# A change to a kernel

A Trainium2 kernel in raw Bass. Each change is traced through the code before it is run; then its result is given, and at the end why.

## The inputs

From the reference program:

~~~python
kernel_name = 'mk_audio_tower_d1_tok_audfeat512_r4_913191'
~~~

The reference program's inputs, by name, type and shape:

~~~text
x: float32 [16, 32, 750]
L0_tok_W_ve: float32 [128, 32]
L0_tok_b_ve: float32 [128]
L0_tok_W_lin: float32 [128, 128]
L0_tok_b_lin: float32 [128]
L0_attn_wq: float32 [128, 128]
L0_attn_bq: float32 [128]
L0_attn_wk: float32 [128, 128]
L0_attn_bk: float32 [128]
L0_attn_wv: float32 [128, 128]
L0_attn_bv: float32 [128]
L0_attn_wg: float32 [128, 128]
L0_attn_bg: float32 [128]
L0_ffn_Wr: float32 [128, 8]
L0_ffn_W1: float32 [8, 128, 512]
L0_ffn_b1: float32 [8, 512]
L0_ffn_W2: float32 [8, 512, 128]
L0_ffn_b2: float32 [8, 128]
~~~

## The kernel

This version passes the check below. Parts that the changes do not touch are left out, as marked.

~~~python
from contextlib import ExitStack
import numpy as np
import concourse.bass as bass
from concourse import mybir
F32 = mybir.dt.float32
BF16 = mybir.dt.bfloat16
I32 = mybir.dt.int32
U32 = mybir.dt.uint32
ALU = mybir.AluOpType
ACT = mybir.ActivationFunctionType
AX_X = mybir.AxisListType.X
B, CH, T, D = 16, 32, 750, 128
H, DH = 8, 16
C = 125
NC = T // C
HALF = NC // 2
N = B * T
E, F, CAP = 8, 512, 1024
FT = F // 128
G = CAP // 128
TILES = N // C
# ... lines 22 to 30 left out
HOT_PARTS = 3
# ... lines 32 to 36 left out
def item(no):
    return Item(no, no // 2, no % 2)
def early(it, n):
    return it is not None and isinstance(it.no, int) and it.no < n
# ... lines 41 to 44 left out
PER_BLOCK = B // BLOCKS
# ... lines 46 to 53 left out
        own, after, before = 0 <= n < B, n + 1 < B, n >= 1
# ... lines 55 to 132 left out
def program(nc, x, w1, b1, w2, b2, consts, bias_row, out):
# ... lines 134 to 139 left out
    with ExitStack() as ctx:
# ... lines 141 to 144 left out
        def sem(name):
            return ctx.enter_context(nc.semaphore(name))
        cst = sb("cst", [128, consts.shape[1]])
        numbers16 = sb("numbers16", [128, (128 + G) * RUN + TILES], BF16)
        def const(name, rows=128):
            at, n = CONSTS[name]
            return cst[0:rows, at:at + n]
        ident = const("ident")
# ... lines 153 to 221 left out
        read = {u: sem(f"read_{u}") for u in UNITS}
# ... lines 223 to 240 left out
        def chunk(c):
            return slice(c * C, (c + 1) * C)
# ... lines 243 to 254 left out
        def _(sp):
# ... lines 256 to 262 left out
            def load(it):
                j, lo, slot = it // PER_BLOCK, it % PER_BLOCK * CH, it % PER_BLOCK
# ... lines 265 to 277 left out
                for at in (0, 64):
                    sp.dma_start(e_in[slot][at:at + CH, :], s_norm[j % 2][mine, :]).then_inc(e_loaded[slot], 16)
                    if it:
                        sp.dma_start(e_in[slot][at + CH:at + CH + 1, :],
                                     rstd_rows[j % 2][lo:lo + 1, :]).then_inc(e_loaded[slot], 16)
# ... lines 283 to 298 left out
        def _(pe):
            pe.wait_ge(embedding_in, 16 * 2)
            pe.matmul(bank[1][:, 0:CH + 1], const("lin_T"), const("ve"), start=True, stop=True)
            pe.matmul(bank[2][:, 0:E], const("centre"), const("router"), start=True, stop=True).then_inc(setup_pe, 1)
            pe.wait_ge(setup_act, 1)
            pe.matmul(bank[3][:, 0:CH + 1], const("centre"), we_d[:, :], start=True, stop=True).then_inc(setup_pe, 1)
            pe.wait_ge(setup_act, 2)
            centred = wec_d[:, 0:CH].unsqueeze(1).broadcast_to([D, PER_BLOCK, CH])
            for g in range(PER_BLOCK):
                rows = slice(g * CH, (g + 1) * CH)
                pe.matmul(bank[0][rows, 0:128], wec_d[:, 0:CH], centred, start=True, stop=True, skip_group_check=True)
                pe.matmul(bank[0][rows, 128:129], wec_d[:, 0:CH], wec_d[:, CH:CH + 1], start=True, stop=True,
                          skip_group_check=True)
# ... lines 312 to 347 left out
            def values(it, p):
# ... lines 349 to 374 left out
                if j is not None:
                    pe.wait_ge(read["n1"], j + 1)
                    for i in range(2):
                        m = pe.matmul(o[0:C, 2 * D + i * PER_BLOCK:2 * D + (i + 1) * PER_BLOCK],
                                      prod[:, chunk(lower(p) + i)], const("block_mean"), start=True, stop=True,
                                      skip_group_check=True)
# ... lines 381 to 463 left out
            def step(n, own, after, before, last):
# ... lines 465 to 487 left out
                    scores(after, 0)
                    token_units(after, "v", 2)
                if own is not None:
# ... lines 491 to 497 stand in the diff
            act.dma_start(xin[:, 0, :], x_rows[0:128, :]).then_inc(x_in[0], 16)
            for j in range(1, BLOCKS):
                act.dma_start(xin[:, j, :], x_rows[j * 128:(j + 1) * 128, :]).then_inc(x_in[j], 16)
# ... lines 501 to 504 left out
            act.activation(we_d[:, CH:CH + 1], bank[1][:, CH:CH + 1], ACT.Identity, bias=const("lin_bias"))
            act.copy(o_rhs[:, D:D + E], bank[2][:, 0:E]).then_inc(setup_act, 1)
            act.wait_ge(setup_pe, 2)
            act.copy(wec_d[:, :], bank[3][:, 0:CH + 1]).then_inc(setup_act, 1)
# ... lines 509 to 511 left out
            act.activation(b_eps[:, :], bank[2][0:C, 0:1], ACT.Identity, bias=const("eps", C),
                           scale=1.0 / D).then_inc(setup_act, 1)
            act.wait_ge(setup_pe, 4)
            act.copy(h_w[0:CH + 1, :], ps_score[0:CH + 1, 0, 0:D + E])
            act.copy(h_w[64:64 + CH + 1, :], ps_score[64:64 + CH + 1, 0, 0:D + E])
# ... lines 517 to 519 left out
            for at in (0, 64):
                i = act.copy(w_raw[at:at + CH + 1, :, :].rearrange("p k d -> p (k d)"), ps_score[at:at + CH + 1, 1, :])
# ... lines 522 to 577 left out
            def keep_logits(it):
                act.wait_ge(row_done, it + 1)
                act.copy(logits[:, :, it * E:(it + 1) * E], row_sb[it % ROW_BUFS][:, :, D:D + E]).then_inc(logits_kept, 1)
# ... lines 581 to 608 left out
        def _(pool):
# ... lines 610 to 619 left out
            def high_mask(it, p):
# ... lines 621 to 623 left out
                pool.tensor_tensor(scores, scores, const("mask", C)[:, H // 2 * C:].rearrange("p (g i) -> p g i", g=2)
                                   .unsqueeze(2).broadcast_to([C, 2, 2, 2 * C]), ALU.mult).then_inc(high_masked, 1)
# ... lines 626 to 637 left out
            def decay_gate(it):
                pool.wait_ge(read["g1"], it + 1)
                g = gate[it % 2][:, :].rearrange("p (c i) -> p c i", i=C)
                pool.tensor_tensor(g, g, const("gate_decay").unsqueeze(1).broadcast_to([D, NC, C]),
                                   ALU.mult).then_inc(gate_done, 1)
# ... lines 643 to 663 left out
        def _(dve):
# ... lines 665 to 670 left out
            def smooth_diff(j):
# ... lines 672 to 674 left out
                dve.tensor_tensor(diff[:, 1:T], xin[:, j, 1:T], xin[:, j, 0:T - 1], ALU.subtract).then_inc(diff_done, 1)
            def smooth_forward(j):
                dve.wait_ge(diff_done, 2 * j + 2)
                dve.tensor_scalar(last_diff[:, :], diff[:, T - 1:T], 1.0 / ALPHA, None, ALU.mult).then_inc(diff_done, 1)
                if j:
                    dve.wait_ge(smooth_done, j)
                dve.tensor_tensor_scan(fwd[:, :], keep9[:, :], diff[:, :], 0.0, ALU.mult, ALU.add).then_inc(fwd_done, 1)
            def smooth_backward(j):
                dve.wait_ge(diff_done, 2 * j + 3)
                dve.tensor_tensor_scan(bwd[:, ::-1], keep9[:, :], diff[:, ::-1], last_diff[:, 0:1], ALU.mult,
                                       ALU.add).then_inc(bwd_done, 1)
            def smooth_sum(j):
                dve.wait_ge(fwd_done, j + 1)
                dve.wait_ge(bwd_done, j + 1)
                dve.tensor_tensor(smooth[:, j, :], fwd[:, :], bwd[:, :], ALU.add).then_inc(smooth_done, 1)
            def norm_products(j):
# ... lines 691 to 696 left out
                for k in range(2):
                    dve.wait_ge(filled[f"n{k}"], j + 1)
                    dve.scalar_tensor_tensor(prod[:, half_of(k)], bank_of(f"n{k}", j)[:, 0:HALF * C], a_twice[:, 0:1],
                                             smooth[:, j, half_of(k)], ALU.add, ALU.mult).then_inc(read[f"n{k}"], 1)
# ... lines 701 to 705 left out
            def first_roots():
                var = var_tok[:, :, :].rearrange("p c b -> p (c b)")
                dve.wait_ge(rooted, 1)
                dve.reciprocal(root_guess[:, :], root[:, :]).then_inc(root_stepped, 1)
                dve.wait_ge(root_stepped, 1)
                dve.scalar_tensor_tensor(root_step[:, 0, :], root_guess[:, :], -0.5, root_guess[:, :], ALU.mult,
                                         ALU.mult).then_inc(root_stepped, 1)
                dve.wait_ge(root_stepped, 2)
                dve.tensor_tensor(root_step[:, 1, :], root_step[:, 0, :], var, ALU.mult).then_inc(root_stepped, 1)
                dve.wait_ge(root_stepped, 3)
                dve.scalar_tensor_tensor(rstd_tok[:, :, :].rearrange("p c b -> p (c b)"), root_step[:, 1, :], 1.5,
                                         root_guess[:, :], ALU.add, ALU.mult).then_inc(rstd1_done, 1)
# ... lines 718 to 724 left out
            def norm_rows(j):
# ... lines 726 to 728 left out
                for k in range(2):
                    dve.wait_ge(filled[f"r{k}"], j + 1)
                    dve.tensor_tensor(s_norm[j % 2][:, half_of(k)], bank_of(f"r{k}", j)[:, 0:HALF * C],
                                      smooth[:, j, half_of(k)], ALU.mult).then_inc(normed, 1)
            def low_scores(it, p):
# ... lines 734 to 737 left out
                dve.tensor_tensor(prob[no % 2][:, 0:2, :, :],
                                  ps_score[0:C, 0:2, 0:4 * C].rearrange("p g (c i) -> p g c i", c=2),
                                  const("mask", C)[:, 0:H // 2 * C].rearrange("p (g i) -> p g i", g=2)
                                  .unsqueeze(2).broadcast_to([C, 2, 2, 2 * C]), ALU.mult).then_inc(low_masked, 1)
            def gated_out(it, p):
# ... lines 743 to 750 left out
                if j is not None:
# ... lines 752 to 755 left out
                    dve.tensor_scalar(var_tok[:, lower(p):lower(p) + 2, :].rearrange("p c b -> p (c b)"),
                                      o[0:C, 2 * D:2 * D + 2 * PER_BLOCK], b_eps[:, 0:1], None,
                                      ALU.add).then_inc(variances_done, 1)
                dve.tensor_tensor(attn[it % 2][:, pair(p)], o[:, 0:2 * C], gate[it % 2][:, pair(p)],
                                  ALU.mult).then_inc(gated, 1)
            def states(it):
# ... lines 762 to 765 left out
                dve.tensor_tensor(products[:, :, :],
                                  bank_of("s", it)[:, 0:(NC - 1) * 32].rearrange("p (m v) -> p v m", v=32),
                                  const("pair_decay").unsqueeze(2).broadcast_to([D, 32, NC - 1]),
                                  ALU.mult).then_inc(read["s"], 1)
                dve.wait_ge(read["s"], it + 1)
                dve.tensor_tensor_scan(state[:, :, :].rearrange("p v m -> p (v m)"), const("state_decay"),
                                       products[:, :, :].rearrange("p v m -> p (v m)"), 0.0, ALU.mult,
                                       ALU.add).then_inc(state_done, 1)
            def keys(it):
                if it:
                    dve.wait_ge(filled["s"], it)
                for k in range(2):
                    dve.wait_ge(filled[f"t{k}"], it + 1)
                    dve.tensor_tensor(k_tok[:, k * HALF:(k + 1) * HALF, :],
                                      bank_of(f"t{k}", it)[0:C, 0:HALF * D].rearrange("p (c d) -> p c d", d=D),
                                      const("k_decay", C).unsqueeze(1).broadcast_to([C, HALF, D]),
                                      ALU.mult).then_inc(read[f"t{k}"], 1)
# ... lines 783 to 788 left out
            def norm_moments(it):
# ... lines 790 to 796 left out
                dve.tensor_scalar(moments2[:, :, 1], moments2[:, :, 1], EPS, None, ALU.add).then_inc(moments2_step, 1)
# ... lines 798 to 810 left out
            dve.tensor_tensor(a_blk[:, :], bank[0][:, 0:128], const("same_item"), ALU.mult).then_inc(squares_set, 1)
# ... lines 812 to 860 left out
        def s2(name, shape, dt=F32):
            return ctx.enter_context(nc.sbuf_tensor(name, shape, dt))
        lg_rows = s2("lg_rows", [128, T])
        scratch = s2("scratch", [128, T])
# ... lines 865 to 877 stand in the diff
        width = [s2(f"width{k}", [128, 1]) for k in range(2)]
        thresholds = [s2(f"thresholds{k}", [128, 3]) for k in range(2)]
        not_left = s2("not_left", [128, 4])
        counts = s2("counts", [128, 2])
        sign_sums = s2("sign_sums", [128, 2])
        passed = s2("passed", [128, 3])
        steps = s2("steps", [128, 3])
        best = s2("best", [128, 3])
        best_cand = s2("best_cand", [128, 3])
        n_passed = s2("n_passed", [128, 1])
        sure = s2("sure", [128, T])
        band = s2("band", [128, T])
        offsets = s2("offsets", [128, 2])
        sure_rank = s2("sure_rank", [128, T])
        band_rank = s2("band_rank", [128, T])
        place = s2("place", [128, T])
        place_tok = s2("place_tok", [C, E, TILES], I32)
        block_int = s2("block_int", [C, E, TILES], I32)
        slot_int = s2("slot_int", [C, E, TILES], I32)
        block16 = s2("block16", [C, E, TILES], BF16)
        slot16 = s2("slot16", [C, E, TILES], BF16)
        slot_hot = [s2(f"slot_hot{k}", [C, RUNS, 128, RUN], BF16) for k in range(2)]
# ... lines 900 to 917 left out
        banks = [psum(f"bank2_{k}", [128, 512]) for k in range(8)]
        ps_idx, ps_T, ps_H, ps_slot, ps_Y = banks[0], banks[1:3], banks[3:5], banks[5], banks[6:8]
        turned = sem("turned")
        lg_copied = sem("lg_copied")
        dve_step = sem("dve_step")
# ... lines 923 to 927 left out
        exp_sums_done = sem("exp_sums_done")
        sums_spread = sem("sums_spread")
        inverse_done = sem("inverse_done")
# ... lines 931 to 935 left out
        best_step = sem("best_step")
        best_ready = sem("best_ready")
        best_kept = sem("best_kept")
        best_taken = sem("best_taken")
        rows_ranked = sem("rows_ranked")
        offsets_done = sem("offsets_done")
        place_done = sem("place_done")
        place_turned = sem("place_turned")
        split_step = sem("split_step")
        hot_step = sem("hot_step")
        slots_kept = sem("slots_kept")
        hot_done = sem("hot_done")
        idx_ps = sem("idx_ps")
# ... lines 949 to 967 left out
        def final(it, last):
            return last and it.slot == 1
        def parts(it, last):
            if final(it, last):
# ... lines 972 to 982 left out
        def _(sp):
            def load(it):
                one = bass.ds(it.no, 1)
                got = weights_in[it.slot]
                if not early(it, 2):
# ... lines 988 to 990 left out
                if not early(it, 2):
                    sp.wait_ge(y_ps, 2 * (it.no - 1))
                sp.dma_start(w2_sb[it.slot][:, :, :], w2[one].rearrange("a (p t) d -> (a p) t d", t=FT)).then_inc(got, 16)
                if not early(it, 2):
                    sp.wait_ge(y_done, 2 * (it.no - 1))
                sp.dma_start(b2_sb[it.slot][:, :], b2[one].broadcast_to([128, D])).then_inc(got, 16)
            sp.wait_ge(logits_kept, B)
            load(item(0))
            load(item(1))
# ... lines 1000 to 1003 left out
        def _(pe):
            def keep_warm(n, to, width=512):
                for k in range(n):
                    pe.matmul(to[:, 0:width], const("centre"), const("projections")[:, 0:width], start=True, stop=True)
            pe.wait_ge(logits_kept, B)
            for c in range(NC):
                m = pe.transpose(banks[c // HALF][:, chunk(c % HALF)], logits[:, c, :], ident[0:C, 0:C])
# ... lines 1011 to 1024 stand in the diff
                    pe.wait_ge(thresholds_set, r + 1)
                    pe.matmul(banks[5][:, 0:3], const("same_expert"), const("sign_base"), start=True, stop=False,
                              skip_group_check=True)
                    keep_warm(5, banks[7], 128)
                    pe.wait_ge(counted_act, r + 1)
                    pe.matmul(banks[5][:, 1:3], const("same_expert"), sign_sums[:, :], start=False, stop=False,
                              skip_group_check=True)
                    pe.wait_ge(counted_dve, r + 1)
                    pe.matmul(banks[5][:, 0:2], const("same_twice"), counts[:, :], start=False, stop=True,
                              skip_group_check=True).then_inc(totals_done, 1)
                    keep_warm(2, banks[7], 128)
            keep_warm(6, banks[7])
            pe.wait_ge(rows_ranked, 1)
            pe.matmul(banks[4][:, 0:1], const("earlier_row"), sure_rank[:, T - 1:T], start=True, stop=True)
            pe.matmul(banks[4][:, 1:2], const("earlier_row"), band_rank[:, T - 1:T], start=True, stop=False,
                      skip_group_check=True)
            pe.matmul(banks[4][:, 1:2], const("same_expert"), sure_rank[:, T - 1:T], start=False, stop=True,
                      skip_group_check=True).then_inc(offsets_done, 1)
            keep_warm(3, banks[3])
            pe.wait_ge(place_done, 1)
            for c in range(NC):
                m = pe.transpose(banks[6 + c // 4][0:C, (c % 4) * 128:(c % 4 + 1) * 128], place[:, chunk(c)], ident)
# ... lines 1047 to 1069 stand in the diff
                    pe.wait_ge(takenT_done, it.no * 2)
                    for g in range(4):
# ... lines 1072 to 1078 stand in the diff
                    pe.wait_ge(takenT_done, it.no * 2 + k + 1)
                    for f in range(FT):
                        u = k * FT + f
                        pe.wait_ge(hidden_done, it.no * 8 + max(u - 1, 0))
                        pe.matmul(ps_H[u % 2][:, :], w1_sb[it.slot][:, f * 128:(f + 1) * 128],
                                  takenT[:, k * 512:(k + 1) * 512], start=True, stop=True).then_inc(hidden_ps, 1)
                def second_layer(lo, hi, ps):
                    pe.wait_ge(hidden_done, it.no * 8 + 4 + lo // 4 * 4)
                    pe.wait_ge(y_done, it.no * 2)
                    for g in range(lo, hi):
                        for f in range(FT):
                            m = pe.matmul(ps[:, (g - lo) * D:(g - lo + 1) * D], hidden[:, f, g * 128:(g + 1) * 128],
                                          w2_sb[it.slot][:, f, :], start=(f == 0), stop=(f == FT - 1),
                                          skip_group_check=True)
                    m.then_inc(y_ps, 1)
                first, *rest = parts(it, last)
                if not early(it, 1):
                    turn(1)
                first_layer(0)
                if early(it, 1):
                    turn(1)
                second_layer(*first)
                first_layer(1)
                for part in rest:
                    second_layer(*part)
# ... lines 1104 to 1109 stand in the diff
                    act.wait_ge(thresholds_set, r + 1)
                    act.activation(scratch_act[:, :], lg_rows[:, :], ACT.Sign, bias=thresholds[j % 2][:, 2:3], scale=-1.0,
                                   accum_out=sign_sums[:, 1:2])
                    act.activation(scratch_act_part[:, :], lg_rows[:, DVE_PART:T], ACT.Sign, bias=thresholds[j % 2][:, 1:2],
                                   scale=-1.0, accum_out=sign_sums[:, 0:1]).then_inc(counted_act, 1)
            act.wait_ge(top_done, 1)
            act.wait_ge(counted_act, ROUNDS)
            act.activation(scratch_act[:, :], lg_rows[:, :], ACT.Exp, bias=neg_top[:, 0:1],
                           accum_out=exp_sum[:, :]).then_inc(exp_done, 1)
            def normalise(it, k):
                act.wait_ge(taken_in[it.slot][k], it.pair * 64 + 64)
                act.wait_ge(taken_turned, it.no * 2)
                for g in range(4 * k, 4 * k + 4):
                    i = act.activation(takenN[:, g, :], taken[it.slot][:, g, 0:D], ACT.Identity,
                                       bias=taken[it.slot][:, g, MEAN_AT:MEAN_AT + 1],
                                       scale=taken[it.slot][:, g, RSTD_AT:RSTD_AT + 1])
                i.then_inc(taken_normed, 1)
            def weights_of(it, groups=slice(0, G)):
                for half in range(groups.start // 4, groups.stop // 4):
                    act.wait_ge(taken_in[it.slot][half], it.pair * 64 + 64)
                act.wait_ge(weight_done, it.no)
                act.activation(weight_exp[:, groups],
                               taken[it.slot][:, groups, bass.ds(it.no + D, 1)].rearrange("p g a -> p (g a)"),
                               ACT.Exp, bias=neg_top[:, bass.ds(it.no + 1, 1)]
                               ).then_inc(half_weights if groups.stop < G else weight_step, 1)
            def step(it, last):
                def copy_turned(k):
                    act.wait_ge(taken_turned, it.no * 2 + k + 1)
                    act.wait_ge(hidden_ps, it.no * 8)
                    act.copy(takenT[:, k * 512:(k + 1) * 512], ps_T[k][:, :]).then_inc(takenT_done, 1)
                def gelus(k):
                    for f in range(FT):
                        u = k * FT + f
                        act.wait_ge(hidden_ps, it.no * 8 + u + 1)
                        act.activation(hidden[:, f, k * 512:(k + 1) * 512], ps_H[u % 2][:, :], ACT.Gelu,
                                       bias=b1_sb[it.slot][:, f:f + 1]).then_inc(hidden_done, 1)
                if early(it, 1):
                    normalise(it, 0)
# ... lines 1148 to 1153 stand in the diff
                    copy_turned(1)
                gelus(0)
# ... lines 1156 to 1161 stand in the diff
                if not final(it, last):
# ... lines 1163 to 1169 stand in the diff
            last_token = pool.to_reg(N - 1)
            def carry_waits(count):
                pool.wait_ge(carried, count)
                pool.tensor_tensor(carrier[:, :], const("ones")[0:1, 0:1], const("ones")[0:1, 0:1],
                                   ALU.mult).then_inc(carried, 1)
            def take(it):
                pool.wait_ge(idx_done, it.no + 1)
                if not early(it, 2):
                    pool.wait_ge(taken_normed, it.no * 2 - 2)
                    pool.wait_ge(weight_step, it.no - 1)
                carry_waits(0 if early(it, 1) else it.no * 3 - 2)
# ... lines 1181 to 1185 left out
            with pool.Fori(0, ROUNDS // UNROLL) as i:
                for j in range(UNROLL):
                    r = i * UNROLL + j
                    pool.wait_ge(round_step, r * 6 + 6)
                    pool.tensor_tensor(best_cand[:, :], passed[:, :], const("bigs"), ALU.mult).then_inc(best_step, 1)
                    pool.wait_ge(best_step, r * 2 + 1)
                    pool.tensor_tensor(best_cand[:, :], best_cand[:, :], const("bigs"), ALU.subtract).then_inc(best_step, 1)
                    pool.wait_ge(best_step, r * 2 + 2)
                    pool.tensor_tensor(best_cand[:, :], best_cand[:, :], thresholds[j % 2][:, :], ALU.add
                                       ).then_inc(best_ready, 1)
            for k in range(ROW_BUFS):
                pool.wait_ge(rows_out[k], 16 * len(range(k, B, ROW_BUFS)))
                pool.wait_ge(h2_out[k], 16 * len(range(k, B, ROW_BUFS)))
            take(item(0))
            def step(it, last):
                if not final(it, last):
                    after = Item(it.no + 1, it.pair + it.slot, 1 - it.slot)
                    take(after)
                for k, (lo, hi, _) in enumerate(parts(it, last)):
# ... lines 1205 to 1207 left out
                    carry_waits(it.no * 3 + k + (1 if final(it, last) else 2))
                    for g in range(lo, hi):
                        pool.indirect_dma_start(
                            out=out_rows[:, :], out_offset=bass.IndirectOffsetOnAxis(ap=idx_add[it.slot][:, g:g + 1], axis=0),
                            in_=y[it.slot][:, g, :], in_offset=None, bounds_check=last_token, oob_is_err=True,
                            compute_op=ALU.add).then_inc(added[it.slot], 16)
            all_experts(pool, step)
            for k in range(2):
                pool.wait_ge(added[k], E // 2 * 128)
# ... lines 1217 to 1247 stand in the diff
                                                ALU.mult, ALU.add)
            def failed_ones(k):
# ... lines 1250 to 1262 stand in the diff
                    now, narrower = width[j % 2], width[1 - j % 2]
                    dve.wait_ge(thresholds_set, r + 1)
                    dve.tensor_scalar(scratch[:, :], lg_rows[:, :], thresholds[j % 2][:, 0:1], None, ALU.is_lt, ALU.add,
                                      accum_out=counts[:, 0:1])
                    dve.tensor_scalar(scratch_part[:, :], lg_rows[:, 0:DVE_PART], thresholds[j % 2][:, 1:2], None, ALU.is_lt,
                                      ALU.add, accum_out=counts[:, 1:2]).then_inc(counted_dve, 1)
                    dve.scalar_tensor_tensor(low[:, :], n_passed[:, :], width[1 - j % 2][:, 0:1], low[:, :], ALU.mult,
                                             ALU.add).then_inc(round_step, 1)
                    failed_ones(1 - j % 2).then_inc(round_step, 1)
                    dve.wait_ge(round_step, r * 6 + 1)
                    dve.tensor_scalar(narrower[:, :], now[:, :], 0.25, None, ALU.mult).then_inc(round_step, 1)
# ... lines 1274 to 1280 left out
                    dve.tensor_scalar(passed[:, :], banks[5][:, 0:3], float(2 * (N - CAP)), None, ALU.is_le, ALU.add,
                                      accum_out=n_passed[:, :]).then_inc(round_step, 1)
                    dve.wait_ge(round_step, r * 6 + 6)
                    dve.scalar_tensor_tensor(thresholds[1 - j % 2][:, :], n_passed[:, 0:1].broadcast_to([128, 3]),
                                             now[:, 0:1], steps[:, :], ALU.mult, ALU.add).then_inc(thresholds_set, 1)
            failed_ones(1).then_inc(round_step, 1)
            dve.wait_ge(round_step, ROUNDS * 6 + 1)
            tighten().then_inc(dve_step, 1)
            dve.wait_ge(dve_step, 8)
            dve.tensor_scalar(sure[:, :], lg_rows[:, :], not_left[:, 3:4], None, ALU.is_gt).then_inc(dve_step, 1)
# ... lines 1291 to 1293 left out
            dve.tensor_reduce(low[:, :], best[:, :], AX_X, ALU.max).then_inc(best_taken, 1)
            dve.wait_ge(dve_step, 9)
            dve.wait_ge(best_taken, 1)
            dve.scalar_tensor_tensor(band[:, :], lg_rows[:, :], low[:, 0:1], sure[:, :], ALU.is_ge,
                                     ALU.subtract).then_inc(dve_step, 1)
            ones = const("ones")[:, 0:1].broadcast_to([128, T])
            dve.tensor_tensor_scan(sure_rank[:, :], ones, sure[:, :], 0.0, ALU.mult, ALU.add)
            dve.wait_ge(dve_step, 10)
            dve.tensor_tensor_scan(band_rank[:, :], ones, band[:, :], 0.0, ALU.mult, ALU.add).then_inc(rows_ranked, 1)
            dve.wait_ge(offsets_done, 1)
            dve.tensor_copy(offsets[:, :], banks[4][:, 0:2]).then_inc(dve_step, 1)
            dve.wait_ge(dve_step, 11)
            dve.scalar_tensor_tensor(sure_rank[:, :], sure_rank[:, :], offsets[:, 0:1], sure[:, :], ALU.add, ALU.mult)
            dve.scalar_tensor_tensor(band_rank[:, :], band_rank[:, :], offsets[:, 1:2], band[:, :], ALU.add,
                                     ALU.mult).then_inc(dve_step, 1)
            dve.wait_ge(dve_step, 12)
            dve.scalar_tensor_tensor(place[:, :], sure_rank[:, :], -1.0, band_rank[:, :], ALU.add,
                                     ALU.add).then_inc(place_done, 1)
            def split_places(lo, hi, step):
                for k, (first, last) in enumerate(((0, 4), (4, NC))):
                    dve.wait_ge(place_turned, k + 1)
                    dve.tensor_copy(place_tok[:, lo:hi, first * B:last * B],
                                    banks[6 + k][0:C, 0:(last - first) * 128].rearrange("p (t e) -> p e t", e=E)[:, lo:hi, :]
                                    ).then_inc(split_step, 1)
                mine = slice(lo, hi)
                dve.wait_ge(split_step, step + 2)
                dve.tensor_scalar(block_int[:, mine, :], place_tok[:, mine, :], 7, None, ALU.arith_shift_right)
                dve.tensor_scalar(slot_int[:, mine, :], place_tok[:, mine, :], 127, None,
                                  ALU.bitwise_and).then_inc(split_step, 1)
                dve.wait_ge(split_step, step + 3)
                dve.tensor_copy(block16[:, mine, :], block_int[:, mine, :])
                dve.tensor_copy(slot16[:, mine, :], slot_int[:, mine, :]).then_inc(split_step, 1)
                dve.wait_ge(split_step, step + 4)
# ... lines 1327 to 1330 left out
            tile_nos = numbers16[0:C, at:at + TILES].rearrange("p (u t) -> p u t", t=RUN).unsqueeze(2)
            def hot(it, ks=range(HOT_PARTS)):
                mine = bass.ds(it.no, 1)
                if early(it, 2):
                    slots = slot16[:, mine, :].rearrange("p a (u t) -> p (a u) t", t=RUN).unsqueeze(2)
                else:
                    own = ps_slot[0:C, it.slot * TILES:(it.slot + 1) * TILES]
                    slots = own.rearrange("p (u t) -> p u t", t=RUN).unsqueeze(2)
                blocks = block16[:, mine, :].rearrange("p a (u t) -> p (a u) t", t=RUN).unsqueeze(2)
                if 0 in ks:
                    dve.wait_ge(hot_done, it.no * HOT_PARTS)
                    if not early(it, 2):
# ... lines 1343 to 1345 left out
                    if not early(it, 2):
                        dve.wait_ge(idx_ps, it.no - 1)
                    dve.wait_ge(hot_step, it.no + 1)
                    dve.tensor_scalar(block_val[it.slot][:, :, 0:G, :], block_hot[:, :, :, :], const("partition", C), None,
                                      ALU.mult)
                    dve.tensor_tensor(block_val[it.slot][:, :, G:2 * G, :], block_hot[:, :, :, :],
                                      tile_nos.broadcast_to([C, RUNS, G, RUN]), ALU.mult)
                n = RUNS // HOT_PARTS
                if not early(it, 2):
                    dve.wait_ge(slots_kept, it.no - 1)
                for k in ks:
# ... lines 1357 to 1359 left out
            def list_out(it):
                dve.wait_ge(idx_ps, it.no + 1)
                dve.tensor_scalar(idx_tile[:, :], ps_idx[:, G:2 * G], float(C), None, ALU.mult).then_inc(idx_step, 1)
                if not early(it, 2):
# ... lines 1364 to 1367 left out
                dve.tensor_tensor(idx[it.slot][:, :], idx_tile[:, :], ps_idx[:, 0:G], ALU.add).then_inc(idx_done, 1)
            split_places(0, 1, 0)
            hot(item(0))
            list_out(item(0))
# ... lines 1372 to 1384 stand in the diff
                    return dve.tensor_scalar(weight[:, groups], weight_exp[:, groups], inv_sum[:, bass.ds(it.no, 1)], None,
                                             ALU.mult)
                dve.wait_ge(y_done, it.no * 2)
                if early(it, 1):
# ... lines 1389 to 1393 left out
                if not early(it, 2):
# ... lines 1395 to 1397 left out
                for k, (lo, hi, ps) in enumerate(parts(it, last)):
                    if early(it, 1) and k:
# ... lines 1400 to 1402 left out
                    dve.tensor_tensor(y_sum[:, lo:hi, :], ps[:, 0:(hi - lo) * D].rearrange("p (g d) -> p g d", d=D),
                                      b2_sb[it.slot][:, :].unsqueeze(1).broadcast_to([128, hi - lo, D]), ALU.add
                                      ).then_inc(y_step, 1)
                    dve.wait_ge(y_step, it.no * 2 + k + 1)
                    if early(it, 1) and k == 0:
# ... lines 1408 to 1421 left out
    data = {name: np.ascontiguousarray(inputs[name]) for name in _INS}
# ... lines 1423 to 1438 left out
~~~

## The check

Each version is built for the chip and then run in the instruction-level simulator with its race detector on. The run must end, and the outputs must be finite and agree with the reference within bounds. A version can fail by a data race, a semaphore race, a deadlock, NaN or inf, wrong values, a read of memory that it has not written, or a refusal by the build. The simulator fills memory that was never written with NaN and refuses most reads of bytes that still belong to an earlier tile.

## Change 1, to the kernel above

~~~diff
--- before.py
+++ after.py
@@ -491,7 +491,7 @@
                     values(own, 2)
             all_steps(step)
             pe.wait_ge(high_copied, B * PAIRS)
-            for k in range(7):
+            for k in range(5):
                 pe.matmul(ps_score[:, 3, :], const("centre"), const("projections"), start=True, stop=True)
         @block.scalar
         def _(act):
@@ -865,13 +865,13 @@
         scratch_part = s2("scratch_part", [128, DVE_PART])
         scratch_act = s2("scratch_act", [128, T])
         scratch_act_part = s2("scratch_act_part", [128, T - DVE_PART])
-        row_ends = s2("row_ends", [128, 2])
+        row_ends = s2("row_ends", [128, 4])
         ends = s2("ends", [1, 2, E])
-        ends_all = s2("ends_all", [128, 2, E])
         ends_sel = s2("ends_sel", [128, 2, E])
         top_low = s2("top_low", [128, 2])
         neg_top = s2("neg_top", [128, 1 + E])
         exp_sum = s2("exp_sum", [128, 1])
+        gelu_table = s2("gelu_table", [128, 1])
         exp_sums = s2("exp_sums", [128, E])
         inv_sum = s2("inv_sum", [128, E])
         low = s2("low", [128, 1])
@@ -1011,14 +1011,15 @@
                 if c % HALF == HALF - 1:
                     m.then_inc(turned, 1)
             keep_warm(2, banks[7])
-            pe.wait_ge(dve_step, 2)
-            for k in range(2):
+            pe.wait_ge(dve_step, 4)
+            for k in range(4):
                 m = pe.transpose(banks[2][0:1, k * 128:(k + 1) * 128], row_ends[:, k:k + 1], ident)
             m.then_inc(ends_turned, 1)
+            keep_warm(2, banks[7], 128)
             pe.wait_ge(ends_done, 2)
             pe.matmul(banks[3][:, 0:2 * E], const("ones")[0:1, :], ends[:, :, :].rearrange("p k e -> p (k e)"),
                       start=True, stop=True).then_inc(ends_spread, 1)
-            keep_warm(1, banks[7])
+            keep_warm(5, banks[7], 128)
             with pe.Fori(0, ROUNDS // UNROLL) as i:
                 for j in range(UNROLL):
                     r = i * UNROLL + j
@@ -1047,23 +1048,25 @@
                 if c in (3, NC - 1):
                     m.then_inc(place_turned, 1)
             keep_warm(5, banks[3])
-            def index(it):
+            def index(it, ks=range(HOT_PARTS)):
+                n = TILES // HOT_PARTS
                 pe.wait_ge(idx_done, it.no)
-                for t in range(TILES):
+                for t in range(ks.start * n, ks.stop * n):
                     if t % (TILES // HOT_PARTS) == 0:
                         if early(it, 1) and t:
-                            keep_warm(1, banks[3])
+                            keep_warm(2, banks[3], 128)
                         pe.wait_ge(hot_done, it.no * HOT_PARTS + t // (TILES // HOT_PARTS) + 1)
                     m = pe.matmul(ps_idx[:, 0:2 * G], slot_hot[it.slot][:, t // RUN, :, t % RUN],
                                   block_val[it.slot][:, t // RUN, :, t % RUN],
                                   start=(t == 0), stop=(t == TILES - 1))
-                m.then_inc(idx_ps, 1)
+                if ks.stop == HOT_PARTS:
+                    m.then_inc(idx_ps, 1)
             index(item(0))
-            keep_warm(4, banks[3])
-            pe.wait_ge(exp_sums_done, 1)
-            pe.matmul(banks[4][:, 0:E], const("ones"), exp_sums[:, :], start=True, stop=True).then_inc(sums_spread, 1)
-            keep_warm(8, banks[3])
-            pe.wait_ge(inverse_done, 1)
+            keep_warm(14, banks[3], 128)
+            index(item(1), range(0, 1))
+            keep_warm(4, banks[3], 128)
+            index(item(1), range(1, 2))
+            keep_warm(1, banks[3], 128)
             def step(it, last):
                 def turn(k):
                     pe.wait_ge(taken_normed, it.no * 2 + k + 1)
@@ -1072,7 +1075,12 @@
                         m = pe.transpose(ps_T[k][:, g * 128:(g + 1) * 128], takenN[:, 4 * k + g, :], ident)
                     m.then_inc(taken_turned, 1)
                 turn(0)
-                if not final(it, last):
+                if early(it, 1):
+                    index(item(1), range(2, HOT_PARTS))
+                    pe.wait_ge(exp_sums_done, 1)
+                    pe.matmul(banks[5][:, 0:E], const("ones"), exp_sums[:, :], start=True, stop=True
+                              ).then_inc(sums_spread, 1)
+                elif not final(it, last):
                     index(Item(it.no + 1, it.pair + it.slot, 1 - it.slot))
                 pe.wait_ge(weights_in[it.slot], it.pair * 64 + 64)
                 def first_layer(k):
@@ -1104,6 +1112,10 @@
             all_experts(pe, step)
         @block.scalar
         def _(act):
+            for k in range(2):
+                act.wait_ge(dve_step, 2 * k + 2)
+                act.copy(lg_rows[:, k * HALF * C:(k + 1) * HALF * C], banks[k][:, 0:HALF * C]).then_inc(lg_copied, 1)
+            act.wait_ge(lg_copied, 2)
             with act.Fori(0, ROUNDS // UNROLL) as i:
                 for j in range(UNROLL):
                     r = i * UNROLL + j
@@ -1148,6 +1160,7 @@
                 copy_turned(0)
                 if early(it, 1):
                     weights_of(it, slice(0, 4))
+                    act.activation(gelu_table[:, :], neg_top[:, 0:1], ACT.Gelu)
                 act.wait_ge(weights_in[it.slot], it.pair * 64 + 64)
                 act.wait_ge(y_ps, it.no * 2)
                 if not early(it, 1):
@@ -1156,6 +1169,8 @@
                 if early(it, 1):
                     normalise(it, 1)
                     copy_turned(1)
+                if final(it, last):
+                    weights_of(it)
                 gelus(1)
                 if early(it, 1):
                     weights_of(it, slice(4, G))
@@ -1163,7 +1178,8 @@
                     after = Item(it.no + 1, it.pair + it.slot, 1 - it.slot)
                     normalise(after, 0)
                     normalise(after, 1)
-                    weights_of(after)
+                    if not last:
+                        weights_of(after)
             all_experts(act, step)
         @block.gpsimd
         def _(pool):
@@ -1217,31 +1233,29 @@
         @block.vector
         def _(dve):
             dve.tensor_copy(numbers16[:, :], const("numbers"))
+            dve.memset(passed[:, :], 1.0)
+            dve.memset(thresholds[1][:, :], 0.0)
             for k in range(2):
                 dve.wait_ge(turned, k + 1)
-                dve.tensor_copy(lg_rows[:, k * HALF * C:(k + 1) * HALF * C], banks[k][:, 0:HALF * C]
-                                ).then_inc(lg_copied, 1)
-            dve.wait_ge(lg_copied, 2)
-            dve.tensor_reduce(row_ends[:, 0:1], lg_rows[:, :], AX_X, ALU.max).then_inc(dve_step, 1)
-            dve.tensor_reduce(row_ends[:, 1:2], lg_rows[:, :], AX_X, ALU.min).then_inc(dve_step, 1)
+                for m, op in enumerate((ALU.max, ALU.min)):
+                    dve.tensor_reduce(row_ends[:, 2 * m + k:2 * m + k + 1], banks[k][:, 0:HALF * C], AX_X, op
+                                      ).then_inc(dve_step, 1)
             dve.wait_ge(ends_turned, 1)
             for k, op in enumerate((ALU.max, ALU.min)):
-                dve.tensor_reduce(ends[:, k, :], banks[2][0:1, k * 128:(k + 1) * 128].rearrange("p (b e) -> p e b", e=E),
+                dve.tensor_reduce(ends[:, k, :], banks[2][0:1, k * 256:(k + 1) * 256].rearrange("p (c e) -> p e c", e=E),
                                   AX_X, op).then_inc(ends_done, 1)
             dve.wait_ge(ends_spread, 1)
-            dve.tensor_copy(ends_all[:, :, :].rearrange("p k e -> p (k e)"), banks[3][:, 0:2 * E]).then_inc(dve_step, 1)
-            dve.wait_ge(dve_step, 3)
-            dve.tensor_tensor(ends_sel[:, :, :], ends_all[:, :, :],
+            dve.tensor_tensor(ends_sel[:, :, :], banks[3][:, 0:2 * E].rearrange("p (k e) -> p k e", e=E),
                               const("expert_of").unsqueeze(1).broadcast_to([128, 2, E]), ALU.mult).then_inc(dve_step, 1)
-            dve.tensor_scalar(neg_top[:, 1:1 + E], ends_all[:, 0, :], -1.0, None, ALU.mult)
-            dve.wait_ge(dve_step, 4)
+            dve.tensor_scalar(neg_top[:, 1:1 + E], banks[3][:, 0:E], -1.0, None, ALU.mult)
+            dve.wait_ge(dve_step, 5)
             dve.tensor_reduce(top_low[:, :], ends_sel[:, :, :], AX_X, ALU.add).then_inc(dve_step, 1)
-            dve.wait_ge(dve_step, 5)
+            dve.wait_ge(dve_step, 6)
+            dve.tensor_copy(low[:, :], top_low[:, 1:2])
+            dve.tensor_scalar(width[0][:, :], top_low[:, 0:1], top_low[:, 1:2], 0.25, ALU.subtract, ALU.mult
+                              ).then_inc(dve_step, 1)
+            dve.tensor_copy(not_left[:, 3:4], top_low[:, 0:1])
             dve.tensor_scalar(neg_top[:, 0:1], top_low[:, 0:1], -1.0, None, ALU.mult).then_inc(top_done, 1)
-            dve.tensor_tensor(width[1][:, :], top_low[:, 0:1], top_low[:, 1:2], ALU.subtract).then_inc(dve_step, 1)
-            dve.tensor_copy(low[:, :], top_low[:, 1:2])
-            dve.wait_ge(dve_step, 6)
-            dve.tensor_scalar(width[0][:, :], width[1][:, :], 0.25, None, ALU.mult).then_inc(dve_step, 1)
             dve.wait_ge(dve_step, 7)
             def steps_from_low(to, w):
                 return dve.scalar_tensor_tensor(to[:, :], const("k_of"), w[:, 0:1], low[:, 0:1].broadcast_to([128, 3]),
@@ -1250,13 +1264,11 @@
                 return dve.scalar_tensor_tensor(not_left[:, 0:3], passed[:, :], BIG, thresholds[k][:, :], ALU.mult, ALU.add)
             def tighten():
                 return dve.tensor_reduce(not_left[:, 3:4], not_left[:, :], AX_X, ALU.min)
-            dve.memset(passed[:, :], 1.0)
-            dve.memset(thresholds[1][:, :], 0.0)
-            dve.tensor_copy(not_left[:, 3:4], top_low[:, 0:1])
             dve.memset(n_passed[:, :], 0.0)
             dve.tensor_copy(best[:, :], top_low[:, 1:2].broadcast_to([128, 3]))
             dve.tensor_copy(best_cand[:, :], top_low[:, 1:2].broadcast_to([128, 3])).then_inc(best_ready, 1)
             steps_from_low(thresholds[0], width[0]).then_inc(thresholds_set, 1)
+            dve.wait_ge(lg_copied, 2)
             with dve.Fori(0, ROUNDS // UNROLL) as i:
                 for j in range(UNROLL):
                     r = i * UNROLL + j
@@ -1372,13 +1384,15 @@
             split_places(1, E, 4)
             dve.wait_ge(exp_done, 1)
             dve.tensor_scalar(exp_sums[:, :], const("expert_of"), exp_sum[:, 0:1], None, ALU.mult).then_inc(exp_sums_done, 1)
-            dve.wait_ge(sums_spread, 1)
-            dve.reciprocal(inv_sum[:, :], banks[4][:, 0:E]).then_inc(inverse_done, 1)
             hot(item(1))
             def step(it, last):
                 if not final(it, last):
                     after = Item(it.no + 1, it.pair + it.slot, 1 - it.slot)
                     list_out(after)
+                if early(it, 1):
+                    dve.wait_ge(sums_spread, 1)
+                    dve.reciprocal(inv_sum[:, :], banks[5][:, 0:E]).then_inc(inverse_done, 1)
+                    dve.wait_ge(inverse_done, 1)
                 if not last:
                     hot(Item(it.no + 2, it.pair + 1, it.slot), (0,))
                 def weights(groups):
~~~

### Trace

1. Hunks in order.
- PE tail of the first part: warm-up matmuls into `ps_score[:, 3, :]` go from 7 to 5.
- SBUF: `row_ends` becomes [128, 4], `ends_all` goes, `gelu_table` [128, 1] is new.
- PE: waits for `dve_step` 4, makes four transposes into `banks[2][0:1, 0:512]`, and changes `keep_warm` on `banks[7]`.
- PE `index` takes `ks`. Parts 0 and 1 of item 1 move before the expert loop, and the `exp_sums` matmul and the `inverse_done` wait leave that place.
- PE `step`, item 0: part 2 of item 1, then the `exp_sums` matmul into `banks[5]` instead of `banks[4]`.
- ACT: copies `banks[k]` to `lg_rows` behind `dve_step` 2k+2.
- ACT: a Gelu into `gelu_table`; `weights_of` for the final item moves before `gelus(1)`.
- DVE: two memsets move up, reductions read PSUM, `ends_sel` and `neg_top` read `banks[3]`, `width[0]` is formed in one instruction, and a `lg_copied` wait is new.
- DVE: the reciprocal moves into `step` of item 0 and reads `banks[5]`.

2. `dve_step` count. Old: reductions 1, 2, then 3 to 7. New: reductions 1 to 4, `ends_sel` 5, `top_low` 6, `width[0]` 7. The later `wait_ge(dve_step, 8)` after `tighten()` still matches.

3. Do ACT and DVE meet in `banks[0]` or `banks[1]`? For k = 0 DVE waits on `turned` 1 and reduces `banks[0]` twice (counts 1, 2); ACT reads it after 2. For k = 1, ACT waits for 4. DVE is in `banks[1]` while ACT is in `banks[0]`, so the banks differ. HALF·C = 375 columns, two halves give T = 750. The next PE write to these banks, `ps_idx = banks[0]`, follows the round loop, which ACT enters after `lg_copied` 2. DVE reads `lg_rows` after its new `wait_ge(lg_copied, 2)`.

4. `row_ends` layout. Column 2m+k gives max0, max1, min0, min1. The transposes place them at 0, 128, 256, 384, filling 512 fp32, one bank. Slice `k*256:(k+1)*256` with `(c e)` gives c = 32 per expert, max over the first 256 and min over the rest. Each transpose has `start` semantics but nothing accumulates, so the data stays.

5. Moved DVE setup. Both reads of `banks[3]` follow `ends_spread` 1 and have one PSUM tensor input each. PE next writes `banks[3]` after the round loop. `low` is copied just before the instruction that raises `dve_step` to 7, and the Trainium skill ("PSUM — Partial Sum Buffer") gives the VectorE queue as strict FIFO; `steps_from_low` sits behind the wait for 7. `neg_top[:, 0:1]` carries `top_done` itself. `width[1]` is no longer set up; `narrower` writes it in round 0. However `scalar_tensor_tensor(low, n_passed, width[1 - j % 2][:, 0:1], low, ...)` is printed before that write.

6. Round 0 by hand: r = 0, j = 0, `now = width[0]`, `narrower = width[1]`. Order on DVE:
- two counting `tensor_scalar`;
- `dve.scalar_tensor_tensor(low[:, :], n_passed[:, :], width[1 - j % 2][:, 0:1], low[:, :], ALU.mult, ALU.add)`, which reads `width[1]`;
- `failed_ones(1)`, which reads `passed` and `thresholds[1]`, both still memset;
- the wait for `round_step` 1, then the write of `narrower = width[1]`.

Who writes `width[1]` before that read? In the old code it was `dve.tensor_tensor(width[1][:, :], top_low[:, 0:1], top_low[:, 1:2], ALU.subtract)`. The diff removes that line, and the new `tensor_scalar` writes only `width[0]`. The lines between the setup and the loop head all stand in the diff or in the printed kernel: `steps_from_low`, `failed_ones`, `tighten`, the memset of `n_passed`, the copies into `best` and `best_cand`, the wait for `lg_copied` 2. None names `width[1]`. `n_passed` is 0 in this round, so the old code needed only a finite value there. Now the pointer scalar comes from bytes never written under the name `width1`. The tensor is allocated by `s2` in the second part; its bytes are either untouched or left from an earlier tensor. If the read is refused, the run stops there; if it returns the NaN fill, 0 × NaN puts NaN into `low` and thereby into the later thresholds. This happens on every schedule.

7. PE order before the expert loop. `index(item(1), range(0, 1))` waits on `idx_done` 1 and `hot_done` 4. DVE runs `list_out(item(0))`, `split_places(1, E, 4)`, waits on `exp_done`, writes `exp_sums`, then `hot(item(1))`, which now needs nothing further from PE in the printed lines. The n = 96/3 = 32 tiles per part keep `start` at t = 0 and `stop` at t = 95. Between the parts PE writes `banks[3]` and `banks[1]`, never `banks[0]`, so the group's bits survive. `idx_ps` rises to 2 only after part 2, and `list_out(item 1)` waits for it.

8. `banks[5]` for the sums. Its last earlier reader is DVE's `passed` in the final round, which precedes `rows_ranked`, on which PE waits. `banks[5]` is also `ps_slot`, read in `hot` for items 2 and up at `it.slot * TILES`, columns 0 to 95 for slot 0, overlapping 0:8. The writer of `ps_slot` (`slots_kept`) lies in lines left out; whether it is ordered against the new matmul cannot be settled from the printed lines. It would come long after round 0.

9. The removed `pe.wait_ge(inverse_done, 1)` kept `ps_H[1] = banks[4]` from overwriting the sums. With the sums in `banks[5]` that guard has no further task. DVE waits on `inverse_done` itself before `weights` reads `inv_sum`.

10. ACT. The Gelu reads `neg_top[:, 0:1]` behind the earlier `top_done` wait and writes a tile with no printed reader. For `weights_of`: item 6 (last pair, slot 0) skips it, and item 7 calls it before `gelus(1)`, waiting on `weight_done` 7, which belongs to item 6's work on DVE. The total of `weight_step` increments is unchanged, and the last `take`, for item 7, waits on `weight_step` 6, reached in item 5's step.

11. Weighing. Steps 2 to 4, 7, 9 and 10 close. Step 8 leaves a possible late conflict in `banks[5]`. Step 6 is certain and comes first, in round 0 of the threshold search: a direct read of `width[1]` that no instruction has written. The forecast is a refusal of that read as unwritten memory, with NaN spreading through `low` as the second most likely report.

Verdict before the run: it reads memory that it has not written, or goes out of bounds (chance of passing: 3 in 100).

### Result

The version read memory that it had not written, or went out of bounds.

~~~text
RuntimeError: Attempt to read data for sbuf tensor width1 (id: 82) accessed memory that's potentially conflicting with
  - xin (line 157, 
~~~

## Trying a fix

Step 6 found this fault: `width1` in the message is `width[1]`, read in round 0 by the update of `low`, and its bytes still belong to `xin`. The message is cut after line 157. A finite first value is needed, ordered before the loop.

~~~diff
--- before.py
+++ after.py
@@ -1253,4 +1253,5 @@
             dve.wait_ge(dve_step, 6)
             dve.tensor_copy(low[:, :], top_low[:, 1:2])
+            dve.memset(width[1][:, :], 0.0)
             dve.tensor_scalar(width[0][:, :], top_low[:, 0:1], top_low[:, 1:2], 0.25, ALU.subtract, ALU.mult
                               ).then_inc(dve_step, 1)
~~~

The memset precedes the instruction that raises `dve_step` to 7, and DVE waits for 7 before the loop, so round 0 reads an ordered zero and `low` keeps its value. It stands after the `turned` waits, where the old write stood, and changes no count. The remaining risk is a fault hidden so far: `banks[5]` against the slot copies, which are likely DVE's own. Chance of passing: 83 in 100.

The patched version passed the check.

The run confirms that the memset gives `width[1]` a value in time and that no fault hidden behind the refused read fails the check; the patched version was not run on a chip. The patch cures the fault and gives up no part of the change beyond one small DVE instruction. A place beside `dve.memset(n_passed[:, :], 0.0)`, ordered by `thresholds_set`, would also do. The forecast's remark on the slot copies guessed at left-out lines.

## Why change 1 failed

The deciding rule comes from the check: most reads of bytes that an earlier tensor still owns are refused, and this one is, even though the value is then multiplied by zero. Before the change, `dve.tensor_tensor(width[1][:, :], top_low[:, 0:1], top_low[:, 1:2], ALU.subtract)` protected the read.

On a chip (not run) finite leftover bytes would also give 0, while bytes that decode as NaN or inf would spoil `low`. The printed lines do not settle what those bytes hold.

The trace in hindsight. Step 6 decided it, by the right cause. The result settles its open branch: the read was refused before any NaN arose.

Step 10 is false in "`weight_step` 6, reached in item 5's step": item 0's own calls give 1 and `weights_of(after)` in step k gives k + 2, so 6 is reached in item 4's step.

Step 4 guessed the transposes' `start` flag. Steps 7, 8 and 10 rested partly on left-out lines. The failing run stopped before the `banks[5]` matmul that step 8 doubted. The patched version keeps that matmul and passed, so the check found no conflict there; the slot copy itself is still not printed.

To carry over. When setup instructions before a loop are fused or removed, list every buffer they wrote and run the first trip by hand for both halves of an alternating pair such as `width[j % 2]`. An operand that is multiplied by zero in that trip is still read and needs a writer under its own name.
